# A change to a kernel

A Trainium2 kernel in raw Bass. Each change is traced through the code before it is run; then its result is given, and at the end why.

## The inputs

From the reference program:

~~~python
kernel_name = 'mk_seq_preln_d2_jaxref_r4_9aa738'
~~~

The reference program's inputs, by name, type and shape:

~~~text
L0_attn_x: float32 [4, 512, 512]
L0_attn_W_qkv: float32 [1536, 512]
L0_attn_W_o: float32 [512, 512]
L0_ffn_w1: float32 [1365, 512]
L0_ffn_w3: float32 [1365, 512]
L0_ffn_w2: float32 [512, 1365]
L1_attn_W_xproj: float32 [160, 512]
L1_attn_W_dt: float32 [512, 128]
L1_attn_b_dt: float32 [512]
L1_attn_A_log: float32 [512, 16]
L1_attn_D_param: float32 [512]
L1_ffn_ln1_w: float32 [512]
L1_ffn_ln2_w: float32 [512]
L1_ffn_kv_d_w: float32 [512, 128]
L1_ffn_q_d_w: float32 [512, 128]
L1_ffn_k_u_w: float32 [128, 256]
L1_ffn_v_u_w: float32 [128, 512]
L1_ffn_q_u_w: float32 [128, 256]
L1_ffn_rope_k_w: float32 [512, 256]
L1_ffn_rope_q_w: float32 [128, 256]
L1_ffn_o_w: float32 [512, 512]
L1_ffn_sh_gate: float32 [512, 256]
L1_ffn_sh_up: float32 [512, 256]
L1_ffn_sh_down: float32 [256, 512]
L1_ffn_r_gate: float32 [7, 512, 256]
L1_ffn_r_up: float32 [7, 512, 256]
L1_ffn_r_down: float32 [7, 256, 512]
L1_ffn_router_w: float32 [512, 7]
L1_ffn_router_b: float32 [7]
~~~

## The kernel

This version passes the check below. Parts that the changes do not touch are left out, as marked.

~~~python
from contextlib import ExitStack
import numpy as np
import concourse.bass as bass
from concourse import mybir
F32 = mybir.dt.float32
F32R = mybir.dt.float32r
BF16 = mybir.dt.bfloat16
U32 = mybir.dt.uint32
I32 = mybir.dt.int32
ALU = mybir.AluOpType
ACT = mybir.ActivationFunctionType
AX = mybir.AxisListType
P = 128
B, T, C = 4, 512, 512
# ... lines 15 to 21 left out
NM = -(-HID // P)
# ... lines 23 to 31 left out
TSIZE = 2 * NK * P + C
# ... lines 33 to 51 left out
def stack_of(h, j):
    r = NT + 2 * h + j
    return divmod(r, NT) if r < NG * NT else None
def d_transposes():
    for i in range(NT):
        yield ("stack", 1, 0, i), ("dve", "act")[i % 2]
    for u in range(NU + 2):
        h, i = divmod(u, NT)
# ... lines 60 to 82 left out
def build(nc, x_in, pack_in, packb_in, wqkv_in, tern_in, exp_in, tern_q, xg, yg, out):
    KB = 1024
# ... lines 85 to 90 left out
    def at(name, shape, dtype, reg, off=0):
        return nc.alloc_sbuf_tensor_at(name, shape, dtype, offset=offs[reg] + off)
# ... lines 93 to 95 left out
    region("tern", 3 * TSIZE * 4)
# ... lines 97 to 105 left out
    tern = at("tern", [P, 3, TSIZE], F32R, "tern")
# ... lines 107 to 110 left out
    VA = at("VA", [P, NT, NP, 3, HD], F32, "tern")
# ... lines 112 to 148 left out
    GEQ = small("GEQ", [P, NT, 8])
    SLM = small("SLM", [P, 2, NT, 8])
    SLF = small("SLF", [P, 2, NT])
    IDX = small("IDX", [P, 2, NT], U32)
    EBC = small("EBC", [P, OVER, NR])
    EBF = small("EBF", [P, OVER])
    EBI = small("EBI", [P, OVER], I32)
    ONES = at("ONES", [P, P], F32, "ones")
    XNT = at("XNT", [P, NK, T], F32, "arena", 16 * KB)
    QN = at("QN", [P, NT, 32, HD], F32, "arena")
    QKS = at("QKS", [P, 2, 2 * GH, T], F32R, "arena", 24 * KB)
    STK = at("STK", [P, 4, 2 * GH, 4, HD], F32R, "arena", 40 * KB)
    QT = at("QT", [P, NK, T], F32, "arena", 24 * KB)
    KT = at("KT", [P, NK, T], F32, "arena", 32 * KB)
    PT = at("PT", [P, 2, 2, 3 * T], F32, "arena", 40 * KB)
    RA = at("RA", [P, T], F32, "arena", 64 * KB)
    TD = at("TD", [P, T], F32, "arena", 0)
    RDEN = at("RDEN", [P, 16], F32, "arena", 2 * KB)
    AOD = at("AOD", [P, NT, C], F32, "tern")
    AOT = at("AOT", [P, NK, T], F32, "arena", 16 * KB)
    M1 = at("M1", [P, 32, HD], F32, "arena", 48 * KB)
    M2 = at("M2", [P, 32, HD], F32, "arena", 52 * KB)
    SQ = at("SQ", [P, 32, HD], F32, "arena", 56 * KB)
    KVD = at("KVD", [P, T], F32, "tern", 8 * KB)
    QD = at("QD", [P, T], F32, "tern", 10 * KB)
    PD = at("PD", [P, 3, T], F32, "arena", 48 * KB)
    PTD = at("PTD", [P, 3, T], F32, "arena", 54 * KB)
    XNH = at("XNH", [P, NK, T], F32R, "arena")
    XNL = at("XNL", [P, NK, T], F32R, "arena", 8 * KB)
    BTH = at("BTH", [P, 2, T], F32, "arena", 16 * KB)
    BG1 = at("BG1", [P, 2, T], F32, "arena", 20 * KB)
    BG = at("BG", [P, 2, T], F32, "arena", 24 * KB)
    BGH = at("BGH", [P, 2, T], F32R, "arena", 28 * KB)
    BGL = at("BGL", [P, 2, T], F32R, "arena", 32 * KB)
    DL = at("DL", [P, NK, T], F32, "arena")
    U = at("U", [P, NK, T], F32, "arena", 8 * KB)
    DA = at("DA", [P, 2, 2, T], F32, "arena", 24 * KB)
    HS = at("HS", [P, 2, 2, T], F32, "arena", 32 * KB)
    Y = at("Y", [P, NK, T], F32, "arena", 40 * KB)
    DR = at("DR", [P, T], F32, "arena", 48 * KB)
    HC = at("HC", [P, 2, 2, T], F32, "tern")
    R1 = at("R1", [96, T], F32, "tern", 8 * KB)
    BCS = at("BCS", [96, T], BF16, "tern", 10 * KB)
# ... lines 192 to 197 stand in the diff
    ETH = at("ETH", [P, 2, T], F32, "arena", 4 * KB)
    EG1 = at("EG1", [P, 2, T], F32, "arena", 36 * KB)
    ETHF = at("ETHF", [P, 2, T], F32, "arena", 50 * KB)
    EGF = at("EGF", [P, 2, T], F32, "arena", 54 * KB)
    XS = at("XS", [P, NT, C], F32, "v1")
    XB = at("XB", [P, 2, C], F32, "keep", 16 * KB)
    XBT = at("XBT", [P, 2, NK, P], F32, "keep", 20 * KB)
    HB = at("HB", [P, 2, EI], F32, "arena", 50 * KB)
    HBT = at("HBT", [P, 2, 2, P], F32, "arena", 52 * KB)
    ETB = at("ETB", [P, 2, EI], F32, "arena", 54 * KB)
    EGB = at("EGB", [P, 2, EI], F32, "arena", 56 * KB)
    YB = at("YB", [P, 2, C], F32, "arena", 60 * KB)
    GR = (at("GR0", [P, 4, C], F32, "keep", 16 * KB), at("GR1", [P, 2, C], F32, "keep", 24 * KB),
          at("GR2", [P, 2, C], F32, "arena", 60 * KB))
    WF = at("WF", [P, 4, ESIZE], F32, "arena")
    RAW = at("RAW", [P, 2, TSIZE], F32, "ring", 2 * ESIZE * 4)
    LT = at("LT", [P, 2, TSIZE], F32, "keep", 8 * KB)
    assert offs["arena"] + 66 * KB <= 229344, offs["arena"] + 66 * KB - 229344
    def cst(name):
        a, b = PACK[name]
        return pack[:, a:b]
    wo = cst("wo").rearrange("p (k n) -> p k n", k=NK)
    wo1 = cst("wo1").rearrange("p (k n) -> p k n", k=NK)
    wx = cst("wx").rearrange("p (k n) -> p k n", k=NK)
    wbc = cst("wbc").rearrange("p (k n) -> p k n", k=NK)
    wdt = cst("wdt")
    wkvd = cst("wkvd").rearrange("p (k n) -> p k n", k=NK)
    wqd = cst("wqd").rearrange("p (k n) -> p k n", k=NK)
    wq, wk, wv = cst("wq"), cst("wk"), cst("wv")
    wkr = cst("wkr").rearrange("p (k n) -> p k n", k=NK)
    wr = cst("wr").rearrange("p (k n) -> p k n", k=NK)
    ident = cst("ident")
    cos_a = cst("cos").rearrange("p (i d) -> p i d", i=NT)
    sin_a = cst("sin").rearrange("p (i d) -> p i d", i=NT)
    cos_d = cst("cosd").rearrange("p (i s d) -> p i s d", i=NT, s=2)
    sin_d = cst("sind").rearrange("p (i s d) -> p i s d", i=NT, s=2)
    sel = packb[0:96, 0:NS * P].rearrange("p (r n) -> p r n", n=P)
    identb, mask_q, lower, onesb = (packb[:, NS * P + n * P:NS * P + (n + 1) * P] for n in range(4))
    wqkv = ring[:, 0:2, :].rearrange("p s n -> p (s n)").rearrange("p (k n) -> p k n", k=NK)
    x_rows = x_in.rearrange("(b i p) c -> b p i c", b=B + 1, p=P)
    out_rows = out.rearrange("(b i p) c -> b p i c", b=B, p=P)
    A_PLACE = {0: (0, 0), 1: (1, 512), 3: (1, 896), 2: (2, 1024)}
    A_UNIT = [(0, 0, 512), (1, 512, 512), (2, 1024, 256)]
    with ExitStack() as ctx:
        ps = ctx.enter_context(nc.psum_tensor("ps", [P, 8, 512], F32))
        sems = []
        def sem(name):
            s = ctx.enter_context(nc.semaphore(name))
            sems.append(s.num)
            return s
# ... lines 248 to 296 left out
        a_exp = sem("a_exp")
        a_pv = sem("a_pv")
        a_sel = sem("a_sel")
        a_recip = sem("a_recip")
        ones_a = sem("ones_a")
        thr_sum = sem("thr_sum")
        recip_done = sem("recip_done")
        a_head = sem("a_head")
        d_scores = sem("d_scores")
        d_max = sem("d_max")
        d_exp = sem("d_exp")
        d_pv = sem("d_pv")
        d_head = sem("d_head")
        proj_done = sem("proj_done")
        b_h1 = sem("b_h1")
        b_h3 = sem("b_h3")
        b_tanh = sem("b_tanh")
        b_g1 = sem("b_g1")
        b_g = sem("b_g")
        b_hi = sem("b_hi")
        b_lo = sem("b_lo")
        b_down = sem("b_down")
        c_dr = sem("c_dr")
        c_drs = sem("c_drs")
        c_bc = sem("c_bc")
        c_split = sem("c_split")
        c_z = sem("c_z")
        c_abs = sem("c_abs")
        c_exp = sem("c_exp")
        c_ln = sem("c_ln")
        c_rb = sem("c_rb")
        c_bt = sem("c_bt")
        c_bt_out = sem("c_bt_out")
        c_delta = sem("c_delta")
        c_u = sem("c_u")
        c_ut = sem("c_ut")
        c_ut_out = sem("c_ut_out")
        c_ut_first = sem("c_ut_first")
        c_zero = sem("c_zero")
        c_ub = sem("c_ub")
        c_b = sem("c_b")
        c_rowC = sem("c_rowC")
        c_da = sem("c_da")
# ... lines 340 to 345 stand in the diff
        e_zb = sem("e_zb")
        e_sig = sem("e_sig")
        e_step = sem("e_step")
        e_gate = sem("e_gate")
        e_up = sem("e_up")
        e_tanh = sem("e_tanh")
        e_g1 = sem("e_g1")
        e_ge = sem("e_ge")
        e_down = sem("e_down")
        e_acc = sem("e_acc")
        e_comb = sem("e_comb")
        r_mask = sem("r_mask")
        r_count = sem("r_count")
        r_step = sem("r_step")
        r_idx = sem("r_idx")
        r_over = sem("r_over")
        m_x = sem("m_x")
        m_xt = sem("m_xt")
        m_g = sem("m_g")
        m_tanh = sem("m_tanh")
        m_eg = sem("m_eg")
        m_h = sem("m_h")
        m_t = sem("m_t")
        m_ht = sem("m_ht")
        m_d = sem("m_d")
        m_y = sem("m_y")
        assert max(sems) - min(sems) == len(sems) - 1
        HIGH = (slice(0, 2), slice(0, 4, 2))
        LOW = (slice(2, 4), slice(1, 4, 2))
        def stack_parts(g, i, z):
            st = STK[:, i].rearrange("p (s h) a d -> p s h a d", s=2)[:, z]
            qn = QN[:, i].rearrange("p (s h) (o d) -> p s h o d", s=2, o=1)[:, z, GH * g:GH * (g + 1)]
            return st, qn.to_broadcast([P, GH, 2, HD])
        def tile(i):
            return slice(i * P, (i + 1) * P)
        def t_bank(pe, key):
            if T_BEFORE[key]:
                t_emptied(pe, T_BEFORE[key])
            return T_BANK[key]
        def t_emptied(eng, key):
            eng.wait_ge(t_free[T_ENGINE[key]], T_COUNT[key])
        def pe_norm(pe, k, i):
            pe.wait_ge(n_xn, 4 * k + i + 1)
# ... lines 389 to 480 left out
        def heads_of(p):
            g, o = divmod(p, 2)
# ... lines 483 to 510 left out
        def pe_B(pe, experts):
# ... lines 512 to 520 left out
            def up(m):
# ... lines 522 to 527 left out
                for n in range(2):
                    if m >= 2:
                        pe.wait_ge(b_g if n else b_g1, m - 1)
                    for k in range(NK):
                        for a in range(2):
                            w = (n * NK + k) * P
                            last = pe.matmul(ps[:, h_bank(m) + n], tern[:, m % 3, w:w + P], parts[a][:, k],
                                             start=(k + a == 0), stop=(k == NK - 1 and a == 1))
                    last.then_inc(b_h3 if n else b_h1, 1)
            def down(m):
                pe.wait_ge(b_hi, m + 1)
                pe.wait_ge(b_lo, m + 1)
                for i in range(NT):
                    for a in range(2):
                        last = pe.matmul(ps[:, 4 + i], (BGH, BGL)[a][:, m % 2, tile(i)],
                                         tern[:, m % 3, 2 * NK * P:TSIZE],
# ... lines 544 to 553 left out
        def pe_C_prep(pe, experts):
            def low_rank(h):
                half = slice(2 * P * h, 2 * P * (h + 1))
                for k in range(NK):
                    last = pe.matmul(ps[:, 5, half], wx[:, k], XNT[:, k, half], start=(k == 0), stop=(k == NK - 1),
                                     skip_group_check=True)
                last.then_inc(c_dr, 1)
            def expert(n, k0, k1):
                if experts:
                    pe_E_part(pe, 1, n, k0, k1)
            pe.wait_ge(b_g, NM)
            expert(0, 0, NK)
            pe_norm(pe, 2, 0)
            expert(1, 0, 1)
            pe_norm(pe, 2, 1)
            expert(1, 1, 2)
            t_emptied(pe, ("norm", 2, 1))
            pe.wait_ge(x_added, NT + 2)
            low_rank(0)
            pe_norm(pe, 2, 2)
            pe_norm(pe, 2, 3)
            expert(1, 2, 3)
            t_emptied(pe, ("norm", 2, 3))
            pe.wait_ge(c_drs, 1)
            low_rank(1)
            expert(1, 3, NK)
            pe.wait_ge(x_added, 2 * NT)
            pe.wait_ge(c_drs, 2)
            for j in range(NK):
                pe.matmul(ps[:, z_bank(j)], wdt[:, tile(j)], DR[:], start=True, stop=True).then_inc(c_z, 1)
            for k in range(NK):
                last = pe.matmul(ps[0:96, 7], wbc[:, k], XNT[:, k], start=(k == 0), stop=(k == NK - 1))
            last.then_inc(c_bc, 1)
            for j in range(NK):
                pe.wait_ge(c_u, j + 1)
                for i in range(NT):
                    last = pe.transpose(ps[:, z_bank(j), tile(i)], U[:, j, tile(i)], ident)
                last.then_inc(c_ut, 1)
                if j == 1:
                    pe.wait_ge(c_rb, 1)
                    for i in range(NT):
                        last = pe.transpose(ps[:, 5, i * 32:(i + 1) * 32], RB[0:32, tile(i)], ident[0:32, 0:32])
                    last.then_inc(c_bt, 1)
        def pe_C_row(pe, n):
            if n == 0:
# ... lines 599 to 605 stand in the diff
        def pe_C_b(pe, u):
            n, q = divmod(u, 2)
            pe.wait_ge(c_ub, NT * (n + 2) if u else NT)
            if u == 0:
                pe.wait_ge(c_ut_first, 2)
            elif u > 1:
                pe.wait_ge(c_scan, u - 1)
            for jj in range(2):
                for i in range(NT):
                    last = pe.transpose(ps[:, 2 * q + jj, tile(i)], ub(n, i)[:, tile(2 * q + jj)], ident)
            last.then_inc(c_b, 1)
        def pe_C_out(pe, experts):
            pe.wait_ge(c_yt, NK)
            for i in range(NT):
                bank = t_bank(pe, ("y", i))
                for j in range(NK):
                    last = pe.transpose(ps[:, bank, tile(j)], Y[:, j, tile(i)], ident)
                last.then_inc(t_full, 1)
            if experts:
                pe.wait_ge(c_hc, 2 * NS)
                pe.wait_ge(m_y, NB)
                pe.wait_ge(m_ht, NB)
                pe_E_down(pe, 0)
            for i in range(NT):
                pe_norm(pe, 3, i)
                if experts and i != 2:
                    pe_E_down(pe, i + 1 if i < 2 else i)
        def pe_D(pe, experts):
            t_emptied(pe, ("norm", 3, NT - 1))
            for n, w in enumerate((wkvd, wqd)):
                for k in range(NK):
                    last = pe.matmul(ps[:, 2 + n], w[:, k], XNT[:, k], start=(k == 0), stop=(k == NK - 1))
                last.then_inc(lat_done, 1)
            pe.wait_ge(lat_copied, 2)
            if experts:
                pe.wait_ge(e_acc, NT)
            for i in range(NT):
                if i >= 2:
                    pe.wait_ge(rope_parts, 3 * NT + 3 * (i - 1))
                    pe.wait_ge(p_copied, i - 1)
                    pe.wait_ge(v_copied, NT + i - 1)
                b0 = 2 + 3 * (i % 2)
                pe.matmul(ps[:, b0], QD[:, tile(i)], wq, start=True, stop=True)
# ... lines 649 to 660 left out
            for u in range(NU + 4):
                if u < NU:
                    h, i = divmod(u, NT)
                    g, hh = divmod(h, GH)
# ... lines 665 to 683 left out
                if u >= 4:
                    v = u - 4
                    h, i = divmod(v, NT)
# ... lines 687 to 696 left out
        def copy_p(eng, copy, v):
# ... lines 698 to 702 left out
            copy(PTD[:, v % 3, 0:n], ps[:, T_BANK[key], 0:n]).then_inc(t_free[T_ENGINE[key]], 1)
# ... lines 704 to 792 left out
                    pe.wait_ge(e_ge, 2)
                if b >= 2:
                    pe.wait_ge(m_ht, b - 1)
            for k in range(k0, k1):
                last = pe.matmul(ps[:, g_bank(b)], XBT[:, b % 2, k], weights(b)[:, k * C:(k + 1) * C],
                                 start=(k == 0), stop=(k == NK - 1), skip_group_check=True)
            if k1 == NK:
                last.then_inc(m_g, 1)
        def pe_block_t(pe, b):
            pe.wait_ge(m_h, b + 1)
            for m in range(2):
                last = pe.transpose(ps[:, g_bank(b), tile(m)], HB[:, b % 2, tile(m)], ident)
            last.then_inc(m_t, 1)
        def pe_block_down(pe, b):
            pe.wait_ge(m_ht, b + 1)
            pe.wait_ge(dn_loaded[b % w_slots()], 16 * (b // w_slots() + 1))
            if crowded[0]:
                pe.wait_ge(m_xt, min(b + 3, NB))
                if b:
                    pe.wait_ge(m_y, b)
            elif b < 2:
                pe.wait_ge(e_acc, NT)
            else:
                pe.wait_ge(m_y, b - 1)
            for m in range(2):
                c = GU + m * C
                last = pe.matmul(ps[:, d_bank(b)], HBT[:, b % 2, m], weights(b)[:, c:c + C],
                                 start=(m == 0), stop=(m == 1))
            last.then_inc(m_d, 1)
        def pe_scan(pe, experts):
            if not experts:
                pe.wait_ge(masks_loaded, 16)
            pe_C_b(pe, 0)
            if experts:
                pe.wait_ge(e_ge, 2)
            pe_C_b(pe, 1)
            pe_C_row(pe, 0)
            for n in range(NS):
                up = experts and 0 <= n - 1 < NB
                down = experts and 0 <= n - 2 < NB
                if up:
                    pe_block_up(pe, n - 1, 0, 2)
                if experts and n < NB:
# ... lines 836 to 843 stand in the diff
                    pe_block_t(pe, n - 2)
                if up:
                    pe_block_up(pe, n - 1, 3, NK)
                if down:
                    pe_block_down(pe, n - 2)
                if n + 1 < NS:
                    pe_C_b(pe, 2 * n + 3)
        def pe_experts(pe):
            pe_logits(pe)
            pe_E_part(pe, 0, 0, 0, NK)
            pe_counts(pe)
            pe_E_part(pe, 0, 1, 0, NK)
            pe_E_part(pe, 1, 0, 0, NK)
            pe_E_part(pe, 1, 1, 0, NK)
            for i in range(NT):
                pe_E_down(pe, i)
            pe_block_x(pe, 0)
            for b in range(NB + 1):
                if b + 1 < NB:
                    pe_block_x(pe, b + 1)
                if b < NB:
                    pe_block_up(pe, b, 0, 2)
                if b:
                    pe_block_t(pe, b - 1)
                if b < NB:
                    pe_block_up(pe, b, 2, NK)
                if b:
                    pe_block_down(pe, b - 1)
        def v_stats(v, k, i, src):
            v.bn_stats(ST6[:, i], src).then_inc(n_stats, 1)
            v.wait_ge(n_stats, 4 * k + i + 1)
            v.bn_aggr(MV[:, i], ST6[:, i]).then_inc(n_aggr, 1)
        def v_normalize(v, k, i):
            v.wait_ge(n_rstd, 4 * k + i + 1)
            v.wait_ge(n_aggr, 4 * k + i + 1)
            n = T_INDEX["norm", k, i]
            if k == 4:
                v.wait_ge(d_pv, NU)
                v.scalar_tensor_tensor(XS[:, i], ACC[:, i], RS[:, i, 1:2], cst("ln2row"), ALU.mult,
                                       ALU.mult).then_inc(n_xn, 1)
                v.wait_ge(n_xn, 4 * k + i + 1)
                v.tensor_tensor(ACC[:, i], ACC[:, i], X[:, i], ALU.add).then_inc(y_base, 1)
                return
# ... lines 887 to 892 left out
        def v_evac_scaled(v, k, i, dst, w):
            v.wait_ge(t_full, T_INDEX["norm", k, i] + 1)
            v.tensor_tensor(dst[:, :, tile(i)],
                            ps[:, T_BANK["norm", k, i]].rearrange("p (j t) -> p j t", j=NK),
                            w.rearrange("p (j t) -> p j t", t=1).to_broadcast([P, NK, P]),
                            ALU.mult).then_inc(t_free["dve"], 1)
        def evac_stack(eng, copy, s, g, i):
# ... lines 900 to 903 left out
            copy(QKS[:, g % 2, :, tile(i)],
                 ps[:, T_BANK[key]].rearrange("p (j t) -> p j t", j=2 * GH)).then_inc(t_free[T_ENGINE[key]], 1)
        def t_copy(eng, copy, key, dst):
            eng.wait_ge(t_full, T_INDEX[key] + 1)
            copy(dst, ps[:, T_BANK[key]].rearrange("p (j t) -> p j t", j=NK)).then_inc(t_free[T_ENGINE[key]], 1)
# ... lines 909 to 911 left out
        def v_head(v, h):
# ... lines 913 to 916 left out
            v.tensor_tensor(AOD[:, :, h * HD:(h + 1) * HD], o[:, :, 0:HD],
                            DN[:, h % 2].rearrange("p (i d) -> p i d", d=1).to_broadcast([P, NT, HD]),
                            ALU.mult).then_inc(d_head, 1)
        def v_A_pair(v, p):
# ... lines 921 to 928 left out
            v.transpose(RA[:].rearrange("p (k r) -> p k r", r=32),
                        RDEN[:].rearrange("p (k o) -> p k o", o=1).to_broadcast([P, 16, 32])).then_inc(a_recip, 1)
# ... lines 931 to 935 left out
        def v_A(v, experts):
# ... lines 937 to 943 left out
            for i in range(NT + 1):
                if i < NT:
# ... lines 946 to 950 left out
                    v.tensor_tensor(M1[:], qk, cos_a[:, i:i + 1, :].to_broadcast([P, 32, HD]),
                                    ALU.mult).then_inc(rope_parts, 1)
                    for z in range(2):
                        v.tensor_tensor(M2[:, :, z::2], qk[:, :, 1 - z::2],
                                        sin_a[:, i:i + 1, z::2].to_broadcast([P, 32, HD // 2]),
# ... lines 956 to 959 left out
                if i:
# ... lines 961 to 965 left out
                    v.tensor_tensor(QN[:, j], QN[:, j],
                                    RN[:, j].rearrange("p (h d) -> p h d", d=1).to_broadcast([P, 32, HD]),
# ... lines 968 to 1029 left out
        def v_quantise(v, m):
# ... lines 1031 to 1035 left out
            for n, c in enumerate(cols):
                v.scalar_tensor_tensor(tern[:, m % 3, c], raw[:, c], THR[:, n:n + 1], LT[:, m % 2, c],
# ... lines 1038 to 1074 left out
                    v_stats(v, 2, i, X[:, i])
                if i:
                    v_normalize(v, 2, i - 1)
        def v_C_prep(v, experts):
            if experts:
                v_E_gate(v, 1)
                v_E_up(v, 1)
            if not experts:
                for j in range(3):
                    v.wait_ge(quant_stored[j], 16 * ((NM - 1 - j) // 3 + 1))
            def delta(j):
                v.wait_ge(c_ln, j + 1)
                v.scalar_tensor_tensor(DL[:, j], ps[:, z_bank(j)], NBD[:, j:j + 1], U[:, j], ALU.max,
                                       ALU.add).then_inc(c_delta, 1)
                v.wait_ge(c_delta, j + 1)
                v.scalar_tensor_tensor(U[:, j], DL[:, j], cst("bdt")[:, j:j + 1], XNT[:, j], ALU.add,
                                       ALU.mult).then_inc(c_u, 1)
            delta(0)
            delta(1)
            if experts:
                xs_all_sent(v)
            else:
                v.wait_ge(zeros_sent, 16 * -(-NB // NT))
            for j in range(2):
                v.wait_ge(c_ut, j + 1)
                v.tensor_copy(UT[:, :, tile(j)],
                              ps[:, z_bank(j)].rearrange("p (i d) -> p i d", i=NT)).then_inc(c_ut_first, 1)
            v.wait_ge(c_bt, 1)
            v.tensor_copy(BT[:], ps[:, 5, 0:P].rearrange("p (i n) -> p i n", i=NT)).then_inc(c_bt_out, 1)
            delta(2)
            delta(3)
        def p_split(p, experts):
            if experts:
                xs_all_sent(p)
            p.wait_ge(c_rb, 1)
            p.tensor_copy(BCS[:], RB[:]).then_inc(c_split, 1)
            p.wait_ge(c_split, 1)
            p.tensor_tensor(R1[:], RB[:], BCS[:], ALU.subtract).then_inc(c_split, 1)
            p.wait_ge(c_split, 2)
            for p0 in (32, 64):
                p.tensor_copy(BCS[p0:p0 + 32], R1[p0:p0 + 32]).then_inc(c_split, 1)
            p.wait_ge(c_split, 4)
            p.tensor_tensor(R1[64:96], R1[64:96], BCS[64:96], ALU.subtract).then_inc(c_split, 1)
# ... lines 1118 to 1139 stand in the diff
                v_C_out(v, u - 1)
        def v_E_gate(v, m):
            v.wait_ge(e_tanh, m + 1)
            v.scalar_tensor_tensor(eg(m), eth(m), 1.0, ps[:, e_bank(m, 0)],
                                   ALU.add, ALU.mult).then_inc(e_g1, 1)
        def v_E_up(v, m):
            v.wait_ge(e_up, m + 1)
            v.wait_ge(e_g1, m + 1)
            v.tensor_tensor(GE[m][:], eg(m), ps[:, e_bank(m, 1)], ALU.mult).then_inc(e_ge, 1)
        def v_E_acc(v, i):
            v.wait_ge(e_down, i + 1)
            v.scalar_tensor_tensor(ACC[:, i], ps[:, e_down_bank(i)], 1.0 / (2 * SCALING), ACC[:, i], ALU.mult,
                                   ALU.add).then_inc(e_acc, 1)
        def v_block(v, b):
            v.wait_ge(m_tanh, b + 1)
            if b >= 2:
                v.wait_ge(m_h, b - 1)
            v.scalar_tensor_tensor(EGB[:, b % 2], ETB[:, b % 2], 1.0, ps[:, g_bank(b), 0:EI], ALU.add,
                                   ALU.mult).then_inc(m_eg, 1)
            v.wait_ge(m_eg, b + 1)
            if b >= 2:
                v.wait_ge(m_t, b - 1)
            v.tensor_tensor(HB[:, b % 2], EGB[:, b % 2], ps[:, g_bank(b), EI:2 * EI], ALU.mult).then_inc(m_h, 1)
        def v_combine(v, n):
            i, k = divmod(n, 2)
            v.wait_ge(moved[n], 32)
            if k:
                v.wait_ge(e_comb, n)
            v.scalar_tensor_tensor(ACC[:, i], gathered(n), WK[:, i, k:k + 1], ACC[:, i], ALU.mult,
                                   ALU.add).then_inc(e_comb, 1)
        def gathered(n):
            return GR[0][:, n] if n < 4 else GR[n // 2 - 1][:, n % 2]
        def block_xt(eng, copy, b):
            eng.wait_ge(m_x, b + 1)
            if b >= 2:
                eng.wait_ge(m_g, b - 1)
            copy(XBT[:, b % 2], ps[:, x_bank(b)].rearrange("p (j t) -> p j t", j=NK)).then_inc(m_xt, 1)
        def block_ht(eng, copy, b):
            eng.wait_ge(m_t, b + 1)
            if b >= 2:
                eng.wait_ge(m_d, b - 1)
            copy(HBT[:, b % 2], ps[:, g_bank(b), 0:EI].rearrange("p (j t) -> p j t", j=2)).then_inc(m_ht, 1)
        def block_y(eng, copy, b):
# ... lines 1183 to 1185 left out
            copy(YB[:, b % 2], ps[:, d_bank(b)]).then_inc(m_y, 1)
# ... lines 1187 to 1206 left out
        def v_C_end(v, experts):
            for j in range(NK):
                v.wait_ge(c_y, 2 * NS - 3 + j // 2)
                v.scalar_tensor_tensor(Y[:, j], XNT[:, j], cst("dpar")[:, j:j + 1], Y[:, j], ALU.mult,
# ... lines 1211 to 1224 left out
        def v_D(v, experts):
            for i in range(NT):
# ... lines 1227 to 1233 left out
                for s in range(2):
                    ins = v.tensor_tensor(m1[:, s], r[:, s], cos_d[:, i, s:s + 1, :].to_broadcast([P, NH, RD]),
                                          ALU.mult)
                ins.then_inc(rope_parts, 1)
                for z in range(2):
                    a, b = z * RD // 2, (1 - z) * RD // 2
                    for s in range(2):
                        ins = v.tensor_tensor(m2[:, s, :, a:a + RD // 2], r[:, s, :, b:b + RD // 2],
                                              sin_d[:, i, s:s + 1, a:a + RD // 2].to_broadcast([P, NH, RD // 2]),
# ... lines 1243 to 1249 left out
            for u in range(NU + 4):
                h, i = divmod(u, NT)
# ... lines 1252 to 1280 left out
        def v_route(v):
# ... lines 1282 to 1288 left out
            v.tensor_tensor(RT[:], lg, cst("rb").rearrange("p (o e) -> p o e", o=1).to_broadcast([P, NT, 8]),
# ... lines 1290 to 1302 left out
            iota = cst("iota").rearrange("p (o e) -> p o e", o=1).to_broadcast([P, NT, 8])
            for k in range(2):
                ins = v.tensor_tensor(OH[:, k], iota, IF8[:, :, k:k + 1].to_broadcast([P, NT, 8]), ALU.is_equal)
            link(ins)
            v.tensor_tensor(MB[:], OH[:, 0], OH[:, 1], ALU.add).then_inc(r_mask, 1)
            link(v.tensor_tensor(WK[:], V8[:, :, 0:2], RSUM[:].rearrange("p (i o) -> p i o", o=1).to_broadcast([P, NT, 2]),
                                 ALU.mult))
        def v_slots(v):
# ... lines 1311 to 1315 left out
            def row(name, shape, axis):
                return cst(name).rearrange(f"p ({'o n' if axis == 1 else 'n o'}) -> p {'o n' if axis == 1 else 'n o'}",
                                           o=1).to_broadcast(shape)
            v.wait_ge(r_count, 1)
            cum = ps[:, r_bank(), 32:64].rearrange("p (i e) -> p i e", e=8)
            tot = ps[:, r_bank(), 64:72].rearrange("p (e o) -> p e o", o=1).to_broadcast([P, 8, OVER])
# ... lines 1322 to 1328 left out
            link(v.tensor_tensor(GEQ[:], GEQ[:], OVS[:].rearrange("p (o e) -> p o e", o=1).to_broadcast([P, NT, 8]),
                                 ALU.mult))
            link(v.tensor_tensor(CU[:], CU[:], GEQ[:], ALU.add))
            link(v.tensor_tensor(SLM[:], OH[:], CU[:].rearrange("p (o i) e -> p o i e", o=1).to_broadcast([P, 2, NT, 8]),
# ... lines 1333 to 1335 left out
            link(v.tensor_tensor(EBC[:], row("over", [P, OVER, NR], 2),
                                 OVE[:, 0:NR].rearrange("p (o e) -> p o e", o=1).to_broadcast([P, OVER, NR]),
# ... lines 1338 to 1340 left out
        def s_copy_bank(s, key, dst):
            t_copy(s, s.copy, key, dst)
# ... lines 1343 to 1384 left out
        def s_v(s, k, i):
            s.wait_ge(v_done, NT * k + i + 1)
            v = ps[:, 4 + 3 * (i % 2)]
            if k:
                ins = s.copy(V1[:, i, :, 0:HD], v.rearrange("p (h d) -> p h d", d=HD))
            else:
                ins = s.copy(VA[:, i, :, 0::2], v.rearrange("p (h o d) -> p h o d", o=2, d=HD))
            ins.then_inc(v_copied, 1)
        def s_B(s, experts):
            for i in range(NT):
                key = ("norm", 1, i)
                s.wait_ge(t_full, T_INDEX[key] + 1)
                s.copy(XNH[:, :, tile(i)], ps[:, T_BANK[key]].rearrange("p (j t) -> p j t", j=NK)).then_inc(n_hi, 1)
            if not experts:
                s.wait_ge(thr_ready, 5)
            for m in range(NM):
# ... lines 1401 to 1407 left out
                s.copy(BGH[:, m % 2], BG[:, m % 2]).then_inc(b_hi, 1)
        def s_C_prep(s, experts):
            if experts:
                s_tanh(s, 1)
            s.preload_act_table_set("natural_log_exp_and_others")
            for h in range(2):
                for i in (2 * h, 2 * h + 1):
                    s_copy_bank(s, ("norm", 2, i), XNT[:, :, tile(i)])
                half = slice(2 * P * h, 2 * P * (h + 1))
                s.wait_ge(c_dr, h + 1)
                s.copy(DR[:, half], ps[:, 5, half]).then_inc(c_drs, 1)
            for j in range(NK):
                s.wait_ge(c_z, j + 1)
                s.activation(U[:, j], ps[:, z_bank(j)], ACT.Abs, bias=cst("bdt")[:, j:j + 1]).then_inc(c_abs, 1)
                s.wait_ge(c_abs, j + 1)
                s.activation(U[:, j], U[:, j], ACT.Exp, scale=-1.0).then_inc(c_exp, 1)
                s.wait_ge(c_exp, j + 1)
                s.activation(U[:, j], U[:, j], ACT.Ln, bias=1.0).then_inc(c_ln, 1)
                if j == 2:
                    if not experts:
                        for m in range(3):
                            s.wait_ge(quant_stored[m], 16 * ((NM - 1 - m) // 3 + 1))
                    s.wait_ge(c_bc, 1)
                    s.copy(RB[:], ps[0:96, 7]).then_inc(c_rb, 1)
        def s_C_decay(s, u):
            n, q = divmod(u, 2)
            if n == 0:
                s.wait_ge(c_delta, 2 * q + 2)
                s.wait_ge(c_zero, 1)
            if u >= 2:
                s.wait_ge(c_scan, u - 1)
            for jj in range(2):
                j = 2 * q + jj
                s.activation(DA[:, u % 2, jj, 1:T], DL[:, j, 1:T], ACT.Exp,
                             scale=AN[:, j * NS + n:j * NS + n + 1],
                             bias=AB[:, j * NS + n:j * NS + n + 1]).then_inc(c_da, 1)
        def s_C_ub(s, n, i):
            if n >= 2 and i == 0:
                s.wait_ge(c_b, 2 * (n - 1))
            s.activation(ub(n, i), UT[:, i], ACT.Copy, scale=BT[:, i, n:n + 1]).then_inc(c_ub, 1)
        def s_C_ub_half(s, q):
            half = slice(2 * P * q, 2 * P * (q + 1))
            if q == 0:
                s.wait_ge(c_ut_first, 2)
                s.wait_ge(c_bt_out, 1)
            else:
# ... lines 1454 to 1459 stand in the diff
            s_C_decay(s, 1)
            for j in range(2, NK):
                s.wait_ge(c_ut, j + 1)
                s.copy(UT[:, :, tile(j)], ps[:, z_bank(j)].rearrange("p (i d) -> p i d", i=NT)).then_inc(c_ut_out, 1)
# ... lines 1464 to 1469 stand in the diff
                def ub_part(i):
                    if m + 1 < NS:
                        s_C_ub(s, m + 1, i)
                ub_part(0)
                ub_part(1)
# ... lines 1475 to 1480 stand in the diff
                if experts and 0 <= n - 1 < NB:
                    s_block_tanh(s, n - 1)
                ub_part(3)
                s_C_decay(s, 2 * m + 1)
                if done:
                    block_y(s, s.copy, n - 2)
            if experts:
                block_ht(s, s.copy, NB - 1)
                block_y(s, s.copy, NB - 1)
        def s_experts(s):
            s_route(s)
            for m in range(2):
                s_tanh(s, m)
            xs_all_sent(s)
            s.wait_ge(e_up, 2)
            for b in range(2):
                load_rows(s, b)
            block_xt(s, s.copy, 0)
            load_rows(s, 2)
            for b in range(NB + 1):
                if b + 1 < NB:
                    block_xt(s, s.copy, b + 1)
                if b + 3 < NB:
                    load_rows(s, b + 3)
                if b:
                    block_ht(s, s.copy, b - 1)
                if b < NB:
                    s_block_tanh(s, b)
                if b:
                    block_y(s, s.copy, b - 1)
                    store_rows(s, b - 1)
        def s_D(s, experts):
            s.wait_ge(lat_done, 1)
            s.copy(KVD[:], ps[:, 2]).then_inc(lat_copied, 1)
            s.wait_ge(lat_done, 2)
            s.copy(QD[:], ps[:, 3]).then_inc(lat_copied, 1)
            for i in range(NT):
                b0 = 2 + 3 * (i % 2)
                s.wait_ge(qk_done, NT + i + 1)
                qn = QN[:, i].rearrange("p (s h) d -> p s h d", s=2)
                for z, scale in enumerate((SCALE, 1.0)):
                    ins = s.activation(qn[:, z, :, 0:RD],
                                       ps[:, b0 + z, 0:C // 2].rearrange("p (h d) -> p h d", d=RD),
                                       ACT.Copy, scale=scale)
                ins.then_inc(p_copied, 1)
                s_v(s, 1, i)
            for i in range(NT):
                if T_ENGINE["stack", 1, 0, i] == "act":
                    evac_stack(s, s.copy, 1, 0, i)
            for u in range(NU + 2):
                h, i = divmod(u, NT)
                if u < NU:
# ... lines 1533 to 1537 left out
                    if i % 2 == 0 and stack_of(h, i // 2) and T_ENGINE[("stack", 1, *stack_of(h, i // 2))] == "act":
                        evac_stack(s, s.copy, 1, *stack_of(h, i // 2))
                if u >= 2 and T_ENGINE["p", u - 2] == "act":
                    copy_p(s, s.copy, u - 2)
# ... lines 1542 to 1591 left out
                p.tensor_tensor(st[:, :, LOW[z]], qn, st[:, :, HIGH[z]].bitcast(F32),
                                ALU.subtract).then_inc(stack_ready, 1)
        def p_A_select(p, n):
            p.wait_ge(a_exp, 3 * (n + 1))
            square = PT[:, n % 2].rearrange("p x (k q) -> p (x k) q", q=P)
            for blocks in (square[:, 7::12], square[:, 0:21:4]):
                ins = p.affine_select(blocks, blocks, [[0, blocks.shape[1]], [1, P]], ALU.is_ge, 0.0, base=0, channel_multiplier=-1)
            ins.then_inc(a_sel, 1)
        def p_scatter(p):
            p.wait_ge(r_idx, 1)
            for i in range(NT):
                for k in range(2):
                    p.indirect_dma_start(xg, bass.IndirectOffsetOnAxis(ap=IDX[:, k, i:i + 1], axis=0), XS[:, i],
                                         None).then_inc(moved[2 * i + k], 16)
        def p_gather(p, n):
            i, k = divmod(n, 2)
            if n == 0:
                for j in range(2):
                    p.wait_ge(y_stored[j], 16 * (NB // 2))
            p.indirect_dma_start(gathered(n), None, yg,
                                 bass.IndirectOffsetOnAxis(ap=IDX[:, k, i:i + 1], axis=0)).then_inc(moved[n], 16)
        def xs_all_sent(eng):
            for n in range(2 * NT):
                eng.wait_ge(moved[n], 16)
        def p_settle(p):
            for n in range(2 * NT):
                p.wait_ge(moved[n], 32)
            p.dma_reset(range(moved[0].num, moved[-1].num + 1))
        def p_A(p, link, experts):
            p.memset(VA[:, :, :, 1], 1.0).then_inc(ones_a, 1)
            for i in range(NT):
                p_rstd(p, link, 0, i)
            if experts:
                p_scatter(p)
            for n in range(NP):
                p_A_select(p, n)
            if not experts:
                for m in range(2):
                    p_below(p, m)
            for i in range(NT):
                p_rstd(p, link, 1, i)
            if not experts:
                for m in range(2, NM):
# ... lines 1635 to 1643 stand in the diff
                p.tensor_tensor(y, y, HC[:, q], ALU.add).then_inc(c_y, 1)
            p.wait_ge(c_ub, NT * (NS + 1))
            p.memset(V1[:, :, :, HD:HD + 1], 1.0).then_inc(ones_set, 1)
        def p_D(p, link, experts):
            for i in range(NT):
                p_rstd(p, link, 3, i)
            for g in range(NG):
                for i in range(NT):
                    p_stack(p, g, i)
                    if experts and 1 <= g <= NT and i % 2:
                        p_gather(p, 2 * (g - 1) + i // 2)
            for i in range(NT):
                p_rstd(p, link, 4, i)
        def clear():
            nc.all_engine_barrier(sems_to_clear=range(min(sems), max(sems) + 1))
        def prologue():
            with nc.Block() as block:
                @block.sync
                def _(sp):
                    sp.dma_start(pack[:, NLATE:], pack_in[:, NLATE:]).then_inc(const_loaded, 16)
                    sp.dma_start(X[:], x_rows[0]).then_inc(x_loaded, 16)
                    sp.dma_start(wqkv[:], wqkv_in.rearrange("p (k n) -> p k n", k=NK)).then_inc(wqkv_loaded, 16)
                    sp.wait_ge(x_loaded, 16)
                    sp.wait_ge(wqkv_loaded, 16)
                @block.gpsimd
                def _(p):
                    p.memset(HALF[:], -0.5)
                    p.memset(EPS[:], HEAD_EPS)
                    p.memset(PR[:, :, NR:8], -1.0)
                    p.memset(XS[:], 0.0)
                @block.scalar
                def _(s):
                    s.wait_ge(const_loaded, 16)
                    s.activation(AN[:], cst("alog"), ACT.Exp).then_inc(an_exp, 1)
                @block.vector
                def _(v):
                    v.memset(ONES[:], 1.0)
                    v.wait_ge(an_exp, 1)
                    v.tensor_scalar(AN[:], AN[:], -1.0, None, ALU.mult).then_inc(an_neg, 1)
                    v.tensor_scalar(NBD[:], cst("bdt"), -1.0, None, ALU.mult)
                    v.wait_ge(an_neg, 1)
                    v.tensor_tensor(AB[:].rearrange("p (j n) -> p j n", j=NK), AN[:].rearrange("p (j n) -> p j n", j=NK),
                                    cst("bdt").rearrange("p (j n) -> p j n", n=1).to_broadcast([P, NK, NS]), ALU.mult)
            clear()
        def load_tern(sp, m):
            if m >= 3:
                sp.wait_ge(b_down, m - 2)
            sp.dma_start(tern[:, m % 3].bitcast(F32), tern_q[m]).then_inc(tern_loaded[m % 3], 16)
# ... lines 1692 to 1707 left out
        def store_chunk(sp, m):
            sp.dma_start(tern_q[m], tern[:, m % 3].bitcast(F32)).then_inc(quant_stored[m % 3], 16)
# ... lines 1710 to 1859 left out
def kernel(**inputs):
# ... lines 1861 to 1912 left out
    tern = np.zeros((NM, P, TSIZE), np.float32)
    for n, name in enumerate(("L0_ffn_w1", "L0_ffn_w3")):
        w = np.zeros((NM * P, C), np.float32)
        w[:HID] = a[name]
        tern[:, :, n * NK * P:(n + 1) * NK * P] = w.reshape(NM, P, NK, P).transpose(0, 3, 2, 1).reshape(NM, P, -1)
    w = np.zeros((NM * P, C), np.float32)
    w[:HID] = a["L0_ffn_w2"].T
    tern[:, :, 2 * NK * P:] = w.reshape(NM, P, C)
# ... lines 1921 to 1926 left out
    arrays = {
        "x": np.concatenate([a["L0_attn_x"].reshape(B * T, C), np.zeros((T, C), np.float32)]), "pack": pack, "packb": packb,
        "wqkv": np.ascontiguousarray(channel_blocks(a["L0_attn_W_qkv"].T)), "tern": tern, "experts": experts,
# ... lines 1930 to 1940 left out
~~~

## The check

Each version is built for the chip and then run in the instruction-level simulator with its race detector on. The run must end, and the outputs must be finite and agree with the reference within bounds. A version can fail by a data race, a semaphore race, a deadlock, NaN or inf, wrong values, a read of memory that it has not written, or a refusal by the build. The simulator fills memory that was never written with NaN and refuses most reads of bytes that still belong to an earlier tile.

## Change 1, to the kernel above

~~~diff
--- before.py
+++ after.py
@@ -192,6 +192,7 @@
     BT = at("BT", [P, NT, 32], F32, "tern", 11 * KB)
     RB = at("RB", [96, T], F32, "tern", 16 * KB)
     UT = at("UT", [P, NT, C], F32, "v1")
+    CR = (at("CR0", [P, T], F32, "tern", 16 * KB), at("CR1", [P, T], F32, "arena", 48 * KB))
     UBO = at("UBO", [P, NT, C], F32, "arena", 8 * KB)
     UBE = (at("UBE0", [P, 2, C], F32, "keep", 24 * KB), at("UBE1", [P, 2, C], F32, "tern", 12 * KB))
     GE = (at("GE0", [P, T], F32, "arena", 58 * KB), at("GE1", [P, T], F32, "arena", 64 * KB))
@@ -340,6 +341,8 @@
         ones_set = sem("ones_set")
         c_scan = sem("c_scan")
         c_hc = sem("c_hc")
+        c_crow = sem("c_crow")
+        c_hp = sem("c_hp")
         c_y = sem("c_y")
         c_yt = sem("c_yt")
         e_logit = sem("e_logit")
@@ -599,7 +602,7 @@
                 pe.wait_ge(c_split, 6)
                 pe.wait_ge(c_ut_out, 1)
             else:
-                pe.wait_ge(c_hc, 2 * n)
+                pe.wait_ge(c_crow, n)
             pe.matmul(ps[:, 4], sel[:, n], BCS[:], start=True, stop=True).then_inc(c_rowC, 1)
         def ub(n, i):
             return UBO[:, i] if n % 2 else UBE[i // 2][:, i % 2]
@@ -836,8 +839,7 @@
                     pe_block_x(pe, n)
                 if n + 1 < NS:
                     pe_C_b(pe, 2 * n + 2)
-                if n:
-                    pe_C_row(pe, n)
+                    pe_C_row(pe, n + 1)
                 if up:
                     pe_block_up(pe, n - 1, 2, 3)
                 if down:
@@ -1118,22 +1120,29 @@
             p.wait_ge(c_split, 5)
             p.tensor_copy(BCS[64:96], R1[64:96]).then_inc(c_split, 1)
         def v_C_scan(v, u):
-            q = u % 2
+            n, q = divmod(u, 2)
             v.wait_ge(c_b, u + 1)
             v.wait_ge(c_da, 2 * (u + 1))
             if u >= 2:
                 v.wait_ge(c_hc, u - 1)
+                if q:
+                    v.wait_ge(c_hp, n)
             v.tensor_tensor_scan(HS[:, q].rearrange("p j t -> p (j t)"), DA[:, q].rearrange("p j t -> p (j t)"),
                                  ps[:, 2 * q:2 * q + 2].rearrange("p j t -> p (j t)"), 0.0, ALU.mult,
                                  ALU.add).then_inc(c_scan, 1)
         def v_C_out(v, u):
             n, q = divmod(u, 2)
-            v.wait_ge(c_rowC, n + 1)
+            v.wait_ge(c_crow, n + 1)
             v.wait_ge(c_scan, u + 1)
             if u >= 4:
                 v.wait_ge(c_y, u - 3)
-            dst = Y[:, 2 * q:2 * q + 2] if n == 0 else HC[:, q]
-            v.tensor_tensor(dst, HS[:, q], ps[:, 4:5, :].to_broadcast([P, 2, T]), ALU.mult).then_inc(c_hc, 1)
+            if q:
+                dst = Y[:, 2] if n == 0 else HC[:, 1, 0]
+                v.tensor_tensor(dst, HS[:, 1, 0], CR[n % 2][:], ALU.mult).then_inc(c_hc, 1)
+            else:
+                dst = Y[:, 0:2] if n == 0 else HC[:, 0]
+                v.tensor_tensor(dst, HS[:, 0], CR[n % 2][:].rearrange("p (o t) -> p o t", o=1).to_broadcast([P, 2, T]),
+                                ALU.mult).then_inc(c_hc, 1)
         def v_C_step(v, u):
             v_C_scan(v, u)
             if u:
@@ -1454,6 +1463,14 @@
                 s.wait_ge(c_ut_out, 2)
             for i in range(NT):
                 s.activation(ub(0, i)[:, half], UT[:, i, half], ACT.Copy, scale=BT[:, i, 0:1]).then_inc(c_ub, 1)
+        def s_C_crow(s, n):
+            s.wait_ge(c_rowC, n + 1)
+            if n == 0:
+                s.wait_ge(c_bt, 1)
+            if n >= 2:
+                s.wait_ge(c_hp, n - 1)
+                s.wait_ge(c_hc, 2 * n - 2)
+            s.copy(CR[n % 2][:], ps[:, 4]).then_inc(c_crow, 1)
         def s_scan(s, experts):
             s_C_decay(s, 0)
             s_C_ub_half(s, 0)
@@ -1464,6 +1481,7 @@
             s_C_ub_half(s, 1)
             for i in range(NT):
                 s_C_ub(s, 1, i)
+            s_C_crow(s, 0)
             for m in range(1, NS):
                 n = m - 1
                 done = experts and 0 <= n - 2 < NB
@@ -1475,6 +1493,7 @@
                 if experts and 0 <= n < NB:
                     block_xt(s, s.copy, n)
                 s_C_decay(s, 2 * m)
+                s_C_crow(s, m)
                 if done:
                     block_ht(s, s.copy, n - 2)
                 ub_part(2)
@@ -1635,9 +1654,21 @@
                     p_below(p, m)
         def p_C(p, experts):
             p_split(p, experts)
+            def product(n):
+                p.wait_ge(c_scan, 2 * n + 2)
+                p.wait_ge(c_crow, n + 1)
+                if n >= 2:
+                    p.wait_ge(c_y, 2 * n - 2)
+                dst = Y[:, 3] if n == 0 else HC[:, 1, 1]
+                p.tensor_tensor(dst, HS[:, 1, 1], CR[n % 2][:], ALU.mult).then_inc(c_hp, 1)
+            product(0)
             for u in range(2, 2 * NS):
-                q = u % 2
+                n, q = divmod(u, 2)
+                if q:
+                    product(n)
                 p.wait_ge(c_hc, u + 1)
+                if q:
+                    p.wait_ge(c_hp, n + 1)
                 if u >= 4:
                     p.wait_ge(c_y, u - 3)
                 y = Y[:, 2 * q:2 * q + 2]
~~~

### Trace

1. The hunks, in order.
 - New names `CR0` (tern, 16 KB) and `CR1` (arena, 48 KB), 2 KB each.
 - New semaphores `c_crow` and `c_hp`.
 - `pe_C_row` waits on `c_crow, n` in place of `c_hc, 2 * n`.
 - `pe_scan` issues row n+1 after `pe_C_b(pe, 2 * n + 2)`.
 - `v_C_scan` gains a wait on `c_hp`. `v_C_out` reads CR in SBUF instead of PSUM bank 4, and for q = 1 handles only `HS[:, 1, 0]`.
 - `s_C_crow` copies bank 4 to CR. It is called once before the scan loop and once per m.
 - `p_C` gains `product(n)`, which writes `Y[:, 3]` or `HC[:, 1, 1]`.

2. Placement. NK and NT are 4 and T and C are 512, so TSIZE = 1536 and tern holds 3*1536*4 = 18432 bytes. CR0 fills 16384 to 18432 and ends exactly at the region's end. In tern, HC takes 0-8 KB, R1 8-10, BCS 10-11, BT from 11, UBE1 12-16; only RB shares CR0's bytes. CR1 takes arena 48-50 KB: Y ends at 48 KB, HB and ETHF start at 50 KB, and DR shares its bytes. No region grows.

3. Can CR0 overwrite RB while RB is still read? RB's readers are the `p_split` instructions and the PE transposes. `s_C_crow(0)` waits `c_rowC, 1`; row 0 waits `c_split, 6`, the last split, which follows every pool read of RB. It also has `s.wait_ge(c_bt, 1)`, raised by the last of the four transposes. Both kinds of reader are covered.

4. Can CR1 overwrite DR? DR feeds the four `wdt` matmuls, each raising `c_z`. The scalar queue waited `c_z, j + 1` up to 4 in `s_C_prep`, before `s_scan`. Closed. The other later tenants of 48-50 KB (M1, PD, PT) belong to the attention phases, after `c_y` is complete; each final add needs the outputs and products that read CR.

5. CR double buffering. `s_C_crow(2)` overwrites CR0, read by out(0), out(1) and product(0). It waits `c_hp, 1` and `c_hc, 2`: exactly those. At m = 8: `c_hp` 7 covers products 0..6, `c_hc` 14 covers outs 0..13, that is rows 0..6. At m = 15: 14 and 28, rows 0..13. The counts are exact. The consumers wait `c_crow, n + 1`, so each reads its own row's copy.

6. PSUM bank 4. Row n+1 waits `c_crow, n + 1`, so the scalar copy of row n is complete before PE writes the bank. The Trainium skill's PSUM page says two engines on one bank and quadrant at once raise a collision; here write, copy and next write form a semaphore chain. The vector engine no longer reads bank 4 in the scan. At the end the outs wait on `c_crow`, so `c_hc` 32 and `c_yt` still imply that the bank is drained. Row 0 is issued before the loop and n = 0..14 issue rows 1..15, assuming NS = 16; in general each row is issued once.

7. HS slot 1 now has two readers. scan(3) overwrites `HS[:, 1]` and needs out(1) (`c_hc` 2) and product(0). With u = 3, n = 1 it waits `c_hc, 2` and `c_hp, 1`. For u = 2n+1, `c_hp, n` covers product(n-1). Product(n) waits `c_scan, 2 * n + 2`, which is scan(2n+1). Scan(2) uses slot 0 only, with `c_hc` 1 from out(0).

8. Y and HC. For n = 0 the vector engine writes Y[0:2] and Y[2], the pool Y[3]: all four are written. add(3) reads `Y[:, 2:4]` and `HC[:, 1]`, waiting `c_hc, 4` and `c_hp, 2`. Reuse of `HC[:, 1, 1]`: add(u) gives `c_y` u-1, so add(2n-1), its last reader, gives 2n-2, the value in product(n). `HC[:, 1, 0]` is guarded by `c_y, u - 3`, add(u-2). Does the pool's first HC write at tern 6-8 KB race a `store_chunk` DMA in the version without experts? Scalar waited on all three `quant_stored` values before RB, and product waits on the scalar's `c_crow`, so that order is carried.

9. Does the new chain deadlock at the start? PE: C_b(0), C_b(1), row 0, C_b(2), row 1, C_b(3). C_b(2) needs `c_ub` 12, which is ub(0) (8) plus ub(1) (4), all before `s_C_crow(0)`. Scalar then waits row 0, which needs `c_split` and `c_ut_out`, both earlier. Vector: scan 0, scan 1, out 0 (`c_crow` 1), scan 2 (decay 2 at m = 1), out 1, then scan 3, which needs product(0). Pool issues product(0) first, needing only `c_scan` 2 and `c_crow` 1. It moves.

10. Middle trip m. `s_C_crow(m)` needs row m, issued in PE trip m-1 after C_b(2m), which needs `c_ub` 4(m+2), supplied by ub(m) in scalar trip m-1, and `c_scan` 2m-1. Row m itself needs crow(m-1), earlier on scalar. It also needs out(2m-3), issued directly after scan(2m-2) in one `v_C_step`; `s_C_decay(2 * m)` just before already demands that scan. Product(m-2) sits behind add(2m-4), which needs out(2m-4) in step 2m-3. All are earlier.

11. Could expert blocks close a cycle? Before row m, PE passes block_up(m-2) (block_xt(m-2), issued before crow(m) in scalar trip m) — checked by number: trip m has n = m-1, so block_xt(m-2) is in trip m-1. Earlier still, block_down(m-4) in PE trip m-2 needs block_ht(m-4) in scalar trip m-1; that waits block_t(m-4), after row m-1, which only needs crow(m-2). The vector scan driver's lines are left out. Yet v_block(m-2) needs tanh(m-2), already behind decay(2m), hence behind scan(2m-2), and out(2m-3) adjoins that scan. No cycle appears.

12. Pool tail: product(15) precedes add(31), which waits `c_hp, 16`; total `c_y` is 30, matching `v_C_end`'s 2*NS-3+1 = 30. add(2n) comes before product(n) on the pool; it needs out(2n), which needs scan(2n+1), which needs only product(n-1). Satisfied.

13. Operands. The pool product reads and writes SBUF only, as GpSimd must; scalar copies fp32 PSUM to SBUF; shapes are [P, T], or [P, 2, T] by a broadcast middle dim. Each new semaphore has a single incrementing engine, and both lie in the cleared contiguous range. Replacing PE's `c_hc` wait leaves C_b guarded by its own `c_scan` wait.

14. Forecast: the riskiest new access is CR0 over RB, closed by `c_rowC` through `c_split, 6` and by `c_bt, 1`; next is the second reader of HS slot 1, closed by `v.wait_ge(c_hp, n)`. No printed line leaves an access unordered, and no value changes. The remaining doubt is the unprinted scan driver and semaphore total. A pass is expected.

Verdict before the run: it passes the check (chance of passing: 88 in 100).

### Result

The version passed the check. It also gave the right result on a Trainium2 chip.

## Why change 1 passed

A near version failed with a data race:

~~~text
PsumBankConflict: PSUM bank conflict (core 0): DVE READ(ps) and the earlier Activation READ(ps) both use PSUM bank 4, partitions 0-31, and nothing orders them: the earlier instruction is Activation instruction #109 and engine DVE is only synchronized with Activation instructions through #104.
Prior Instruction I-4060 : ACT TensorCopy wait:S[c_bt]>=1 out=[dt.float32@CR0_135_set:[[512, 128], [1, 512]]] in=[dt.float32@ps_set+2048:[[4096, 128], [1, 512]]]  update:S[c_crow]++1
[cut]
~~~

From that version to this one:

~~~diff
--- before.py
+++ after.py
@@ -603,5 +603,4 @@
                 pe.wait_ge(c_ut_out, 1)
             else:
-                pe.wait_ge(c_hc, 2 * n)
                 pe.wait_ge(c_crow, n)
             pe.matmul(ps[:, 4], sel[:, n], BCS[:], start=True, stop=True).then_inc(c_rowC, 1)
@@ -841,6 +840,5 @@
                 if n + 1 < NS:
                     pe_C_b(pe, 2 * n + 2)
-                if n:
-                    pe_C_row(pe, n)
+                    pe_C_row(pe, n + 1)
                 if up:
                     pe_block_up(pe, n - 1, 2, 3)
@@ -1135,5 +1133,5 @@
         def v_C_out(v, u):
             n, q = divmod(u, 2)
-            v.wait_ge(c_rowC, n + 1)
+            v.wait_ge(c_crow, n + 1)
             v.wait_ge(c_scan, u + 1)
             if u >= 4:
@@ -1141,8 +1139,9 @@
             if q:
                 dst = Y[:, 2] if n == 0 else HC[:, 1, 0]
-                v.tensor_tensor(dst, HS[:, 1, 0], ps[:, 4], ALU.mult).then_inc(c_hc, 1)
+                v.tensor_tensor(dst, HS[:, 1, 0], CR[n % 2][:], ALU.mult).then_inc(c_hc, 1)
             else:
                 dst = Y[:, 0:2] if n == 0 else HC[:, 0]
-                v.tensor_tensor(dst, HS[:, 0], ps[:, 4:5, :].to_broadcast([P, 2, T]), ALU.mult).then_inc(c_hc, 1)
+                v.tensor_tensor(dst, HS[:, 0], CR[n % 2][:].rearrange("p (o t) -> p o t", o=1).to_broadcast([P, 2, T]),
+                                ALU.mult).then_inc(c_hc, 1)
         def v_C_step(v, u):
             v_C_scan(v, u)
@@ -1471,4 +1470,5 @@
             if n >= 2:
                 s.wait_ge(c_hp, n - 1)
+                s.wait_ge(c_hc, 2 * n - 2)
             s.copy(CR[n % 2][:], ps[:, 4]).then_inc(c_crow, 1)
         def s_scan(s, experts):
@@ -1494,4 +1494,5 @@
                     block_xt(s, s.copy, n)
                 s_C_decay(s, 2 * m)
+                s_C_crow(s, m)
                 if done:
                     block_ht(s, s.copy, n - 2)
@@ -1500,5 +1501,4 @@
                     s_block_tanh(s, n - 1)
                 ub_part(3)
-                s_C_crow(s, m)
                 s_C_decay(s, 2 * m + 1)
                 if done:
~~~

The easiest place to break is PSUM bank 4 once the scalar engine also reads it. `s.copy(CR[n % 2][:], ps[:, 4])` is released by `c_rowC`. In the near version `v_C_out` also waited on `c_rowC` and read `ps[:, 4]` directly. One matmul therefore released both readers, with nothing between them.

The message names that pair: a DVE read of `ps` against Activation instruction #109, I-4060, which copies into `CR0` and waits on `c_bt`. That identifies it as `s_C_crow(s, 0)`. DVE was synchronized with Activation only through #104. Which of the two DVE products it was is not printed; likely the first, out(0).

The rule comes from the message and from the Trainium skill's PSUM page: two engines on one bank and quadrant collide, reads against reads included.

This version makes `v_C_out` read `CR[n % 2][:]` in SBUF after `v.wait_ge(c_crow, n + 1)`. Bank 4 then has one reader in the scan. `pe.wait_ge(c_crow, n)` holds the next row's matmul until that copy is complete. CR reuse is held by `s.wait_ge(c_hp, n - 1)` and `s.wait_ge(c_hc, 2 * n - 2)`. The near version on a chip: not run.

The trace in hindsight. The forecast was right. Step 6 decided it, though step 14 ranked CR0 over RB as riskiest rather than bank 4.

Step 2, "only RB shares CR0's bytes", is false: `tern[:, 2]` spans 12288 to 18432 bytes and covers them too. Step 11, "issued before crow(m) in scalar trip m", is false: block_xt(m-2) is in trip m-1, as its own sentence then says. Step 12, "needs only product(n-1)", is false: scan(2n+1) also waits on `c_b`, `c_da` and `c_hc`.

NS = 16 was assumed in step 6. Step 11 rested on the unprinted scan driver. The pass settles, for the simulated run, that no deadlock arises and the build accepts the two added semaphores; the separate chip run gave right results.

To carry over. When a change adds a second engine's read of a PSUM bank, check that the old reader is ordered against it or moved to the SBUF copy; a shared wait on the producing matmul does not order the two reads.
